# A change to a kernel

A Trainium2 kernel in raw Bass. Each change is traced through the code before it is run; then its result is given, and at the end why.

## The inputs

From the reference program:

~~~python
kernel_name = 'mk_gnn_resnorm_d1_gnn_r8_62d724'
~~~

The reference program's inputs, by name, type and shape:

~~~text
x: float32 [8192, 256]
src: int32 [131072]
dst: int32 [131072]
edge_attr_64: float32 [131072, 64]
L0_gnn_w_e: float32 [64, 256]
L0_gnn_b_e: float32 [256]
L0_gnn_w1: float32 [256, 256]
L0_gnn_b1: float32 [256]
L0_gnn_w2: float32 [256, 256]
L0_gnn_b2: float32 [256]
L0_gnn_bn1_g: float32 [256]
L0_gnn_bn1_b: float32 [256]
L0_gnn_in_w: float32 [768, 256]
L0_gnn_in_b: float32 [768]
L0_gnn_out_w: float32 [256, 256]
L0_gnn_out_b: float32 [256]
L0_gnn_bn2_g: float32 [256]
L0_gnn_bn2_b: float32 [256]
L0_gnn_m_w1: float32 [256, 512]
L0_gnn_m_b1: float32 [512]
L0_gnn_m_w2: float32 [512, 256]
L0_gnn_m_b2: float32 [256]
L0_gnn_bn3_g: float32 [256]
L0_gnn_bn3_b: float32 [256]
~~~

## The kernel

This version passes the check below. Parts that the changes do not touch are left out, as marked.

~~~python
from contextlib import ExitStack
import concourse.bass as bass
from concourse import mybir
fp32 = mybir.dt.float32
i32 = mybir.dt.int32
ALU = mybir.AluOpType
ACT = mybir.ActivationFunctionType
AX = mybir.AxisListType
N, C, E, ED = 8192, 256, 131072, 64
H, NPG = 4, 32
DH = C // H
CC = C // 128
P = 128
TG = 8
GE = TG * P
NG = E // GE
PG = TG // 2
NP = NG * PG
IT = 32
GI = NG // IT
TI = GI * PG // 2
ND = NP // 2
NB = N // IT
NX = 7
NM = 8
NEA = 3
AHEAD = 3
SLACK = 1
BN_SCALE = 1.0 / (1.0 + 1e-5) ** 0.5
LN_EPS = 1e-5
PER = N // NG
SUB = 4
TS = TG // SUB
W = P // SUB
GW = 2 * NPG
FULL = 512
NJ = N // FULL
RB = FULL // P
V_INB, V_B1, V_B2, V_G1, V_A1, V_OB, V_G2, V_A2, V_MB1, V_MB2, V_G3, V_A3 = (
    0, 6, 8, 10, 12, 14, 16, 18, 20, 24, 26, 28)
NV = 30
NXT, NOT = 3, 2
ROWS, LOADED = 2 * P, 16
SP_ROWS, SP_TURNS, SP_LEAD = 8, 242, 9
ACT_ROWS, ACT_CYCLE, ACT_LEAD = 3, 83, 6
SCALE_TURN, FOLD_TURN, BIAS_TURN = 9, 11, 12
HEADS = {"q": (0, 1), "k": (2, 3), "sc": (4, 6), "soft": (5, 7), "v": (8, 9), "av": (11, 13)}
HEADS_EARLY = {"q": (0, 1), "k": (2, 3), "sc": (4, 5), "soft": (5, 6), "v": (7, 8), "av": (9, 10)}
def heads_base(J):
    return max(16 * J - 12, 12 * J)
BLOCKS = [(FULL * J, FULL) for J in range(12)] + [
    (6144 + 256 * n, 256) for n in range(6)] + [(7680 + 128 * n, 128) for n in range(4)]
NODES = {"w1": (0, 1), "B": (3, 5), "z": (4, 6), "m1": (7, 8, 9, 10), "m2": (11, 13),
         "T": (14, 15), "log": (15, 16), "y": (16, 17), "xn": (8, 9), "out": (17, 18)}
NODES_256 = {"w1": (0,), "B": (1,), "z": (2,), "m1": (2, 3), "m2": (4,), "T": (5,), "log": (6,),
             "y": (7,), "xn": (2,), "out": (8,)}
FIRST_256 = {12: 211, 13: 217, 14: 223, 15: 229, 16: 235, 17: 243}
NODES_128 = {
    18: {"w1": (247,), "B": (248,), "z": (249,), "m1": (249,), "m2": (250,), "T": (251,),
         "log": (252,), "y": (253,), "xn": (247,), "out": (254,)},
    19: {"w1": (250,), "B": (251,), "z": (252,), "m1": (252,), "m2": (253,), "T": (254,),
         "log": (255,), "y": (256,), "xn": (), "out": (257,)},
    20: {"w1": (254,), "B": (255,), "z": (256,), "m1": (256,), "m2": (257,), "T": (258,),
         "log": (259,), "y": (260,), "xn": (252,), "out": (261,)},
    21: {"w1": (256,), "B": (257,), "z": (258,), "m1": (258,), "m2": (259,), "T": (260,),
         "log": (260,), "y": (261,), "xn": (), "out": (262,)},
}
LASTB = 21
SUMS = {2 * n + 1: n for n in range(NG)}
TURNS = 264
CHUNKS = {"w1": CC, "B": CC, "m1": 2 * CC, "m2": CC}
def sp_turn(i):
    return 1 + i * SP_TURNS // (SP_ROWS * ROWS)
def act_turn(i):
    return 3 + i // ROWS * ACT_CYCLE + i % ROWS * (ACT_CYCLE - ACT_LEAD - 1) // ROWS
FETCHED = [2 * (sp_turn(ROWS * (n + 1) - 1) + SP_LEAD) + 1 for n in range(SP_ROWS)]
FETCHED += [2 * (act_turn(ROWS * (n + 1) - 1) + ACT_LEAD) for n in range(ACT_ROWS)]
GATHERED = [q for q in range(NP) if q not in FETCHED]
def uses(b, stage):
    w = BLOCKS[b][1]
    if stage == "T":
        return max(1, w // 256)
    return max(1, CHUNKS[stage] * w // FULL)
def before(b, stage):
    return sum(uses(n, stage) for n in range(b))
def chunks(b, stage, use):
    w = BLOCKS[b][1]
    per = CHUNKS[stage] // uses(b, stage)
    return [(per * use + n, slice(n * w, (n + 1) * w)) for n in range(per)]
def nodes_in(turn, stages):
    found = []
    for b in range(len(BLOCKS)):
        if b < 12:
            plan, base = NODES, 16 * b + 19
        elif b < 18:
            plan, base = NODES_256, FIRST_256[b]
        else:
            plan, base = NODES_128[b], 0
        found += [(b, s, n) for s in stages for n, at in enumerate(plan[s]) if base + at == turn]
    return found
def heads_in(turn, stages):
    found = []
    for J in range(NJ):
        plan = HEADS_EARLY if J < 3 else HEADS
        found += [(J, s, n) for s in stages for n, at in enumerate(plan[s])
                  if heads_base(J) + at == turn]
    return found
def covering(first, last):
    return max(b for b, (n0, w) in enumerate(BLOCKS) if n0 < last and n0 + w > first)
def stores_before(unit):
    return sum(2 if 256 * u >= 7680 else 1 for u in range(unit % 2, unit, 2))
class Kept:
    pass
def gnn_layer(nc, t, out):
    k = Kept()
    k.t, k.out = t, out
    k.sum_dram = nc.dram_tensor("sum_dram", (N, C), fp32, kind="Internal").ap()
    k.oT_dram = nc.dram_tensor("oT_dram", (IT, P, CC, NB), fp32, kind="Internal").ap()
    with ExitStack() as ctx:
        def sb(name, shape, dt=fp32):
            return ctx.enter_context(nc.sbuf_tensor(name, shape, dt))
        k.bank = [ctx.enter_context(nc.psum_tensor(f"bank{n}", [P, 512], fp32)) for n in range(8)]
        k.EA, k.G = k.bank[0:4], k.bank[4]
        k.X = k.bank[5:8]
        k.XA, k.XN, k.KB = k.X
# ... lines 126 to 138 left out
        k.iwT, k.owT = sb("iwT", [P, CC, 3 * C]), sb("owT", [P, CC, C])
        k.w1, k.w2 = sb("w1", [P, CC, C]), sb("w2", [P, CC, C])
        k.m1, k.m2 = sb("m1", [P, CC, 2 * C]), sb("m2", [P, 4, C])
# ... lines 142 to 156 left out
        k.oT = sb("oT", [P, NOT, CC, FULL])
        k.h1, k.o = sb("h1", [P, CC, FULL]), sb("o", [P, CC, FULL])
        k.z, k.h2 = sb("z", [P, CC, FULL]), sb("h2", [P, 4, FULL])
        k.xn = sb("xn", [P, 2, 2, C])
# ... lines 161 to 168 left out
def program(nc, k):
    t, EA, G, KB = k.t, k.EA, k.G, k.KB
    aggT, ident, vecT, s12 = k.aggT, k.ident, k.vecT, k.s12
    xg, ea, msg, onehot = k.xg, k.ea, k.msg, k.onehot
    with ExitStack() as ctx:
        def sem(name):
            return ctx.enter_context(nc.semaphore(name))
# ... lines 176 to 197 left out
        s_sc, s_dif, s_exp, s_prob, s_soft = (sem(n) for n in (
            "s_scores", "s_scores_shifted", "s_exp", "s_probs", "s_softmax_chain"))
        s_av, s_oc = sem("s_attention_out"), sem("s_attention_out_copied")
        s_ost = [sem(f"s_oT_stored_{n}") for n in range(NOT)]
        s_p1, s_h1, s_p2, s_o, s_z = (sem(n) for n in ("s_w1_product", "s_h1", "s_w2_product",
                                                       "s_out_made", "s_z"))
        s_p3, s_h2, s_p4, s_yT, s_t = (sem(n) for n in (
            "s_m1_product", "s_h2", "s_m2_product", "s_yT", "s_y_transposed"))
        s_xn = [sem(f"s_x_rows_{n}") for n in range(2)]
        s_r, s_st, s_mv, s_log, s_root, s_rs, s_y = (sem(n) for n in (
            "s_row", "s_stats", "s_variance", "s_log_variance", "s_root", "s_rstd_chain", "s_y"))
        s_out = [sem(f"s_out_stored_{n}") for n in range(2)]
        s_go = sem("s_general_go")
        g = General(sem)
        block = ctx.enter_context(nc.Block())
        x_blocks = t["x"].rearrange("(i b p) c -> i p b c", b=2, p=P)
        def cols(b):
            w = BLOCKS[b][1]
            at = 0 if w == FULL else b % 2 * 256
            return slice(at, at + w)
        def part(b):
            n0, w = BLOCKS[b]
            return n0 // FULL, slice(n0 % FULL, n0 % FULL + w)
        def rows(b, use):
            n0, w = BLOCKS[b]
            first = n0 % 256 // P
            return n0 // 256 + use, slice(first, first + min(w, 256) // P)
        def bank(b, stage):
            if b == LASTB:
                return EA[("w1", "B", "m1", "m2", "T").index(stage) % 4]
            return k.XA if b in (18, 20) else k.XN
        def row_buffer(n):
            return n % 2 if n < SP_ROWS else 2
        def load_rows(n, i, engine):
            at = (n % (P * LOADED // ROWS)) * (ROWS // LOADED) + i // LOADED
            col = n // (P * LOADED // ROWS) * LOADED
            _, of = nc.values_load_multi_w_load_instructions(
                k.of_rows[at:at + 1, col:col + LOADED], engines=(engine,), min_val=0, max_val=N - 1,
                skip_runtime_bounds_check_because="src holds numbers of rows of x")
            return of
        @block.sync
        def _(sp):
            of_row = [()]
            def fetch_row(n, i):
                if n == 0 and i == 0:
                    sp.wait_ge(s_of_rows, 16)
                if n >= 2 and i == 0:
                    sp.wait_ge(s_seed, FETCHED[n - 2] + 1)
                if i % LOADED == 0:
                    of_row[0] = load_rows(n, i, mybir.EngineType.SP)
                two, e = i // P, i % P
                sp.dma_start(k.rows[e:e + 1, row_buffer(n), two * C:(two + 1) * C],
                             t["x"][bass.ds(of_row[0][i % LOADED], 1), :]
                             ).then_inc(s_row[n][two], 16)
            def load_ea(n):
                if n >= NEA:
                    sp.wait_ge(s_prod, 2 * (n - NEA) + 2)
                sp.dma_start(ea[:, n % NEA, :], t["ea"][n, :, :]).then_inc(s_ea[n % NEA], 16)
            def load_xT(J):
                if J >= NXT:
                    last = covering((J - NXT) * FULL, (J - NXT + 1) * FULL)
                    sp.wait_ge(s_o, before(last + 1, "B"))
                for two in range(2):
                    sp.dma_start(k.xT[:, J % NXT, :, two * NB:(two + 1) * NB],
                                 t["xT"][2 * J + two, :, :, :]).then_inc(s_xT[J % NXT], 16)
            def preload(i):
                if i >= 2:
                    sp.wait_ge(s_pre[i % 2], 16 * (i // 2))
                sp.dma_start(aggT[:, :, i * NB:(i + 1) * NB],
                             t["xT"][i, :, :, :]).then_inc(s_pre[i % 2], 16)
# ... lines 268 to 277 left out
            for turn in range(TURNS):
                i, p = turn // TI, turn % TI
                if turn % 2 == 1 and turn // 2 + 2 < NG:
                    load_ea(turn // 2 + 2)
                if p == 3 and i + AHEAD < IT:
                    preload(i + AHEAD)
                if turn in (2, 12):
                    load_xT(1 if turn == 2 else 2)
                if turn % 16 == 13 and NXT <= (turn + 19) // 16 < NJ:
                    load_xT((turn + 19) // 16)
                for J, _, pair in heads_in(turn - 1, ("av",)):
                    sp.wait_ge(s_oc, 2 * J + pair + 1)
                    sp.dma_start(k.oT_dram[2 * J + pair, :, :, :],
                                 k.oT[:, J % NOT, :, pair * NB:(pair + 1) * NB]
                                 ).then_inc(s_ost[J % NOT], 16)
                for b, stage, use in nodes_in(turn, ("out", "xn")):
                    unit, sub = rows(b, use)
                    if stage == "out":
                        row = BLOCKS[b][0] + use * 256
                        count = (sub.stop - sub.start) * P
                        sp.wait_ge(s_y, before(b, "T") + use + 1)
                        sp.dma_start(k.out[row:row + count, :].rearrange("(b p) c -> p b c", p=P),
                                     k.y[:, unit % 2, sub, :]).then_inc(s_out[unit % 2], 16)
                    else:
                        if unit < 2:
                            sp.wait_ge(s_scaled, 1)
                        else:
                            sp.wait_ge(s_out[unit % 2], 16 * stores_before(unit))
                        sp.dma_start(k.xn[:, unit % 2, :, :], x_blocks[unit, :, :, :]
                                     ).then_inc(s_xn[unit % 2], 16)
                for row in range(SP_ROWS * ROWS):
                    if sp_turn(row) == turn:
                        fetch_row(row // ROWS, row % ROWS)
            def stored():
                for n in range(2):
                    sp.wait_ge(s_out[n], 16 * stores_before(IT + n))
                for n in range(NOT):
                    sp.wait_ge(s_ost[n], 16 * (IT // NOT))
            with sp.If(sp.value_load(k.bad_i[0:1, 0:1], min_val=0, max_val=1) > 0):
                stored()
# ... lines 318 to 321 left out
        def _(pool):
# ... lines 323 to 327 left out
            nc.gpsimd.iota(k.iota[:, :], [[1, W]], base=0, channel_multiplier=0,
                           allow_small_or_imprecise_dtypes=True).then_inc(s_ident, 1)
            nc.gpsimd.iota(k.even[:, :], [[1, 1]], base=0, channel_multiplier=PER,
                           allow_small_or_imprecise_dtypes=True).then_inc(s_ident, 1)
            for slot, q in enumerate(GATHERED):
                if slot == 0:
# ... lines 334 to 349 left out
        def _(act):
# ... lines 351 to 355 left out
            act.dma_start(k.gammas[:, :, :], t["gammas"]).then_inc(s_gam, 16)
            act.dma_start(k.owT[:, :, :], t["out_w"]).then_inc(s_ow, 16)
            act.dma_start(k.w1[:, :, :], t["w1"]).then_inc(s_w1, 16)
            act.dma_start(k.w2[:, :, :], t["w2"]).then_inc(s_w2, 16)
            act.dma_start(k.m1[:, :, :], t["m1"]).then_inc(s_m1, 16)
            act.dma_start(k.m2[:, :, :], t["m2"]).then_inc(s_m2, 16)
            of_row = [()]
            def fetch_row(n, i):
                if n == SP_ROWS and i == 0:
                    act.wait_ge(s_of_rows, 16)
                if n > SP_ROWS and i == 0:
                    act.wait_ge(s_seed, FETCHED[n - 1] + 1)
                if i % LOADED == 0:
                    of_row[0] = load_rows(n, i, mybir.EngineType.Activation)
                two, e = i // P, i % P
                act.dma_start(k.rows[e:e + 1, row_buffer(n), two * C:(two + 1) * C],
                              t["x"][bass.ds(of_row[0][i % LOADED], 1), :]
                              ).then_inc(s_row[n][two], 16)
            def message(q):
                act.wait_ge(s_prod, q // 2 + 1)
                nc.scalar.activation(msg[:, q % NM, :], EA[q % 4][:, :], ACT.Relu
                                     ).then_inc(s_msg, 1)
            def copy_agg(n):
                act.wait_ge(s_seg, n + 1)
                nc.scalar.copy(k.agg[:, :], G[:, 0:C]).then_inc(s_agg, 1)
            def attention(J, stage, n):
                X = k.XA
# ... lines 383 to 407 left out
                if stage == "av":
                    act.wait_ge(s_av, 2 * J + n + 1)
                    if J >= NOT and n == 0:
                        act.wait_ge(s_ost[J % NOT], 32 * (J // NOT))
                    nc.scalar.copy(k.oT[:, J % NOT, :, n * NB:(n + 1) * NB],
                                   X[:, :].rearrange("p (c n) -> p c n", c=CC)).then_inc(s_oc, 1)
            def node(b, stage, use):
                at = cols(b)
                if stage == "w1":
                    act.wait_ge(s_p1, before(b, "w1") + use + 1)
                    for c, of in chunks(b, "w1", use):
                        ins = nc.scalar.activation(k.h1[:, c, at], bank(b, "w1")[:, of], ACT.Relu,
                                                   bias=vecT[:, V_B1 + c:V_B1 + c + 1])
                    ins.then_inc(s_h1, 1)
                if stage == "z":
                    act.wait_ge(s_o, before(b, "B") + use + 1)
                    if b == 0 and use == 0:
                        act.wait_ge(s_bias, 1)
                    for c, _ in chunks(b, "B", use):
                        ins = nc.scalar.activation(k.z[:, c, at], k.o[:, c, at], ACT.Identity,
                                                   bias=k.c3[:, c:c + 1], scale=s12[:, 4 + c:5 + c])
                    ins.then_inc(s_z, 1)
                if stage == "m1":
                    act.wait_ge(s_p3, before(b, "m1") + use + 1)
                    for c, of in chunks(b, "m1", use):
                        ins = nc.scalar.activation(k.h2[:, c, at], bank(b, "m1")[:, of], ACT.Relu,
                                                   bias=k.mb1[:, c:c + 1])
                    ins.then_inc(s_h2, 1)
                if stage == "log":
                    v = before(b, "T") + use
                    _, sub = rows(b, use)
                    act.wait_ge(s_mv, v + 1)
                    nc.scalar.activation(k.logv[:, v % 2, sub], k.mv[:, v % 2, sub, 1], ACT.Ln,
                                         bias=k.eps[:, 0:1]).then_inc(s_log, 1)
                    act.wait_ge(s_log, v + 1)
                    nc.scalar.activation(k.root[:, v % 2, sub], k.logv[:, v % 2, sub], ACT.Exp,
                                         scale=-0.5).then_inc(s_root, 1)
# ... lines 445 to 461 left out
        def _(dve):
            made, soft = [0], [0]
            def step_of(ins):
                ins.then_inc(s_own, 1)
                made[0] += 1
            def settle():
                dve.wait_ge(s_own, made[0])
            def soft_of(ins):
                ins.then_inc(s_soft, 1)
                soft[0] += 1
            lo, hi, base, bad, span, off = (k.lohi[:, n, :] for n in range(6))
            even = k.even[:, 0:1].to_broadcast([P, SUB])
            X = k.XN
# ... lines 475 to 513 left out
            def weights(turn):
                if turn == SCALE_TURN:
                    dve.wait_ge(s_gam, 16)
                    dve.wait_ge(s_ow, 16)
                    dve.wait_ge(s_w2, 16)
                    dve.wait_ge(s_m2, 16)
                    for n, (w, blocks) in enumerate(((k.w2, CC), (k.owT, CC), (k.m2, 4))):
                        ins = nc.vector.scalar_tensor_tensor(
                            w[:, :, :], w[:, :, :], BN_SCALE,
                            k.gammas[:, n:n + 1, :].to_broadcast([P, blocks, C]),
                            ALU.mult, ALU.mult)
                    ins.then_inc(s_scaled, 1)
                    dve.wait_ge(s_vec, 16)
                    for n, v in enumerate((V_G1, V_G2, V_G3)):
                        ins = nc.vector.tensor_scalar(s12[:, 2 * n:2 * n + 2], vecT[:, v:v + 2],
                                                      BN_SCALE, None, ALU.mult)
                    step_of(ins)
                if turn == FOLD_TURN:
                    settle()
                    nc.vector.tensor_tensor(s12[:, 6:8], s12[:, 0:2], s12[:, 2:4], ALU.add)
                    nc.vector.tensor_tensor(k.c0[:, :], s12[:, 0:2], vecT[:, V_B2:V_B2 + 2],
                                            ALU.mult)
                    nc.vector.tensor_tensor(k.fold[:, :], s12[:, 2:4], vecT[:, V_OB:V_OB + 2],
                                            ALU.mult)
                    step_of(nc.vector.tensor_tensor(k.c3[:, :], vecT[:, V_A1:V_A1 + 2],
                                                    vecT[:, V_A2:V_A2 + 2], ALU.add))
                    settle()
                    step_of(nc.vector.tensor_tensor(k.c0[:, :], k.c0[:, :], k.fold[:, :], ALU.add))
                    settle()
                    step_of(nc.vector.tensor_tensor(k.c0[:, :], k.c0[:, :], k.c3[:, :], ALU.add))
                    settle()
                    dve.wait_ge(s_fold, 1)
                    nc.vector.tensor_tensor(k.c0[:, :], k.c0[:, :], X[:, 0:2], ALU.add
                                            ).then_inc(s_c0, 1)
                    dve.wait_ge(s_c0, 1)
                    step_of(nc.vector.tensor_tensor(k.c3[:, :], k.c0[:, :],
                                                    vecT[:, V_MB2:V_MB2 + 2], ALU.add))
                    settle()
                    step_of(nc.vector.tensor_tensor(k.c3[:, :], k.c3[:, :], s12[:, 4:6], ALU.mult))
                    settle()
                    nc.vector.tensor_tensor(k.c3[:, :], k.c3[:, :], vecT[:, V_A3:V_A3 + 2],
                                            ALU.add)
                if turn == BIAS_TURN:
                    dve.wait_ge(s_mc, 1)
                    nc.vector.tensor_tensor(k.mb1[:, :], X[:, 4:8], vecT[:, V_MB1:V_MB1 + 4],
                                            ALU.add).then_inc(s_bias, 1)
# ... lines 560 to 578 left out
            def make_onehot(n):
                if n >= 2:
                    dve.wait_ge(s_seg, n - 1)
                nc.vector.tensor_tensor(
                    onehot[:, n % 2, :, :],
                    KB[:, C:C + W].unsqueeze(1).to_broadcast([P, TG, W]),
                    k.rel[:, n, :].unsqueeze(2).to_broadcast([P, TG, W]),
                    ALU.is_equal).then_inc(s_oh, 1)
            def add_agg(n):
# ... lines 588 to 600 left out
                for sub in range(SUB):
# ... lines 602 to 604 left out
                    nc.vector.tensor_tensor(window, sums[:, :, sub * W:(sub + 1) * W], window,
                                            ALU.add
                                            ).then_inc(s_added if sub == SUB - 1 else s_part, 1)
            def attention(J, stage, n):
                quarter = [slice(m * NPG, (m + 1) * NPG) for m in range(P // NPG)]
# ... lines 610 to 624 left out
                if stage == "soft":
# ... lines 626 to 639 left out
                    ins.then_inc(s_prob, 1)
            def node(b, stage, use):
                at = cols(b)
                J, of_slab = part(b)
                if stage == "B":
                    dve.wait_ge(s_p2, before(b, "B") + use + 1)
                    for c, of in chunks(b, "B", use):
                        ins = nc.vector.scalar_tensor_tensor(
                            k.o[:, c, at], k.xT[:, J % NXT, c, of_slab], s12[:, 6 + c:7 + c],
                            bank(b, "B")[:, of], ALU.mult, ALU.add)
                    ins.then_inc(s_o, 1)
                if stage == "m2":
                    dve.wait_ge(s_p4, before(b, "m2") + use + 1)
                    if use == 0:
                        dve.wait_ge(s_z, before(b + 1, "B"))
                    for c, of in chunks(b, "m2", use):
                        ins = nc.vector.tensor_tensor(k.z[:, c, at], bank(b, "m2")[:, of],
                                                      k.z[:, c, at], ALU.add)
                    ins.then_inc(s_yT, 1)
                if stage not in ("T", "y"):
                    return
                unit, sub = rows(b, use)
                v, count = before(b, "T") + use, sub.stop - sub.start
                row = k.y[:, unit % 2, sub, :]
                stats, mv = k.stats[:, v % 2, sub, :], k.mv[:, v % 2, sub, :]
                if stage == "T":
                    dve.wait_ge(s_t, v + 1)
                    dve.wait_ge(s_xn[unit % 2], 16 * (unit // 2 + 1))
                    nc.vector.tensor_tensor(row, bank(b, "T")[:, 0:count * C].rearrange(
                        "p (b c) -> p b c", c=C), row, ALU.add).then_inc(s_r, 1)
                    dve.wait_ge(s_r, v + 1)
                    for n in range(count):
                        ins = nc.vector.bn_stats(stats[:, n, :], row[:, n, :])
                    ins.then_inc(s_st, 1)
                    dve.wait_ge(s_st, v + 1)
                    for n in range(count):
                        ins = nc.vector.bn_aggr(mv[:, n, :], stats[:, n, :])
                    ins.then_inc(s_mv, 1)
                if stage == "y":
                    root, fix, rstd = k.root[:, v % 2, sub], k.fix[:, sub], k.rstd[:, sub]
                    dve.wait_ge(s_root, v + 1)
                    nc.vector.scalar_tensor_tensor(fix, root, -0.5, root, ALU.mult, ALU.mult
                                                   ).then_inc(s_rs, 1)
                    dve.wait_ge(s_rs, 3 * v + 1)
                    nc.vector.scalar_tensor_tensor(fix, mv[:, :, 1], LN_EPS, fix, ALU.add, ALU.mult
                                                   ).then_inc(s_rs, 1)
                    dve.wait_ge(s_rs, 3 * v + 2)
                    nc.vector.scalar_tensor_tensor(rstd, fix, 1.5, root, ALU.add, ALU.mult
                                                   ).then_inc(s_rs, 1)
                    dve.wait_ge(s_rs, 3 * v + 3)
                    for n in range(count):
                        m = sub.start + n
                        ins = nc.vector.tensor_scalar(row[:, n, :], row[:, n, :], mv[:, n, 0:1],
                                                      k.rstd[:, m:m + 1], ALU.subtract, ALU.mult)
                    ins.then_inc(s_y, 1)
# ... lines 695 to 720 left out
        def _(pe):
            def product(to, blocks, stationary, moving, start=True, stop=True, skip=False):
                for c in range(blocks):
                    ins = nc.tensor.matmul(to, stationary(c), moving(c),
                                           start=start and c == 0, stop=stop and c == blocks - 1,
                                           skip_group_check=skip)
                return ins
            X = k.XN
# ... lines 729 to 741 left out
            pe.wait_ge(s_we, 16)
            def products(d):
                n, h = d // 2, d % 2
                if h == 0:
                    pe.wait_ge(s_ea[n % NEA], 16 * (n // NEA + 1))
                pe.wait_ge(s_seed, 2 * d + 2)
                for two in range(2):
                    for pair in range(2):
                        rows = slice(pair * ED, (pair + 1) * ED)
                        at = (2 * h + two) * P
                        ins = nc.tensor.matmul(EA[(2 * d + pair) % 4][:, two * C:(two + 1) * C],
                                               ea[rows, n % NEA, at:at + P], k.we[rows, :],
                                               start=False, stop=True,
                                               skip_group_check=True)
                ins.then_inc(s_prod, 1)
            def sum_group(n):
                pe.wait_ge(s_msg, PG * (n + 1))
                pe.wait_ge(s_oh, n + 1)
                if n:
                    pe.wait_ge(s_added, n)
                for tile in range(TS):
                    for sub in range(SUB):
                        at = sub * TS + tile
                        q, two = PG * n + at // 2, at % 2
                        ins = nc.tensor.matmul(G[sub * W:(sub + 1) * W, 0:C],
                                               onehot[:, n % 2, at, :],
                                               msg[:, q % NM, two * C:(two + 1) * C],
                                               start=tile == 0, stop=tile == TS - 1)
                ins.then_inc(s_seg, 1)
            def transpose_agg(n):
                pe.wait_ge(s_agg, n + 1)
                for c in range(CC):
                    ins = nc.tensor.transpose(G[:, c * P:(c + 1) * P],
                                              k.agg[:, c * P:(c + 1) * P], ident[:, :])
                ins.then_inc(s_aggT, 1)
            def weights(turn):
                if turn == FOLD_TURN:
                    pe.wait_ge(s_scaled, 1)
                    pe.wait_ge(s_vec, 16)
                    pe.wait_ge(s_spread, 1)
                    for b in range(CC):
                        ins = product(X[:, b:b + 1], CC,
                                      lambda c: k.owT[:, c, b * P:(b + 1) * P],
                                      lambda c: vecT[:, V_INB + 4 + c:V_INB + 5 + c])
                    ins.then_inc(s_fold, 1)
                if turn == BIAS_TURN:
                    pe.wait_ge(s_c0, 1)
                    pe.wait_ge(s_m1, 16)
                    for b in range(4):
                        ins = product(X[:, 4 + b:5 + b], CC,
                                      lambda c: k.m1[:, c, b * P:(b + 1) * P],
                                      lambda c: k.c0[:, c:c + 1])
                    ins.then_inc(s_mc, 1)
            def attention(J, stage, n):
                xT, XA = k.xT[:, J % NXT, :, :], k.XA
                if stage in ("q", "k"):
                    m = n if stage == "q" else 2 + n
                    if m == 0:
                        if J == 0:
                            pe.wait_ge(s_in, 16)
                        else:
                            pe.wait_ge(s_oc, 2 * J)
                        pe.wait_ge(s_xT[J % NXT], 32 * (J // NXT + 1))
                    else:
                        pe.wait_ge(s_qkc, 4 * J + m)
                    product(XA[:, :], CC, lambda c: k.iwT[:, c, m * P:(m + 1) * P],
                            lambda c: xT[:, c, :]).then_inc(s_qk, 1)
                if stage == "sc":
                    if n == 0:
# ... lines 811 to 824 left out
                if stage == "v":
# ... lines 826 to 829 left out
                    for b in range(2):
                        r = (2 * n + b) * P
                        ins = product(XA[:, b * C:(b + 1) * C], CC,
                                      lambda c: xT[:, c, r:r + P],
                                      lambda c: k.iwT[:, c, 2 * C:3 * C])
                    ins.then_inc(s_v, 1)
                if stage == "av":
                    if n == 0:
                        pe.wait_ge(s_vc, 2 * J + 2)
                    else:
                        pe.wait_ge(s_oc, 2 * J + 1)
                    pe.wait_ge(s_prob, 2 * J + n + 1)
                    for b in range(2):
                        for h in range(H):
                            at, col = DH * (h % 2), h // 2 * NB + b * P
                            ins = nc.tensor.matmul(XA[at:at + DH, col:col + P],
                                                   k.vn[:, 2 * n + b, h * DH:(h + 1) * DH],
                                                   k.probT[:, n, b * H + h, :],
                                                   start=True, stop=True)
                    ins.then_inc(s_av, 1)
            def node(b, stage, use):
                n0, w = BLOCKS[b]
                at, to = cols(b), bank(b, stage)
                J, of_slab = part(b)
                if stage == "w1":
                    if use:
                        pe.wait_ge(s_h1, before(b, "w1") + use)
                    else:
                        if b == 0:
                            pe.wait_ge(s_w1, 16)
                            pe.wait_ge(s_bias, 1)
                        elif b < 18:
                            pe.wait_ge(s_r, before(b, "T"))
                        elif b == 18:
                            pe.wait_ge(s_oc, 2 * NJ)
                        elif b < LASTB:
                            pe.wait_ge(s_r, before(b - 1, "T"))
                        pe.wait_ge(s_added, min((n0 + w) // PER + SLACK, NG))
                    for c, of in chunks(b, "w1", use):
                        ins = product(to[:, of], CC, lambda a: k.w1[:, a, c * P:(c + 1) * P],
                                      lambda a: aggT[:, a, n0:n0 + w])
                    ins.then_inc(s_p1, 1)
                if stage == "B":
                    early = b == LASTB
                    if use:
                        pe.wait_ge(s_o, before(b, "B") + use)
                    else:
                        pe.wait_ge(s_oc, (n0 + w + NB - 1) // NB)
                    if early:
                        for c, of in chunks(b, "B", use):
                            product(to[:, of], CC, lambda a: k.owT[:, a, c * P:(c + 1) * P],
                                    lambda a: k.oT[:, J % NOT, a, of_slab], start=c == 0,
                                    stop=False, skip=True)
                    if not use:
                        pe.wait_ge(s_h1, before(b + 1, "w1"))
                    for c, of in chunks(b, "B", use):
                        if not early:
                            product(to[:, of], CC, lambda a: k.owT[:, a, c * P:(c + 1) * P],
                                    lambda a: k.oT[:, J % NOT, a, of_slab], stop=False)
                        ins = product(to[:, of], CC, lambda a: k.w2[:, a, c * P:(c + 1) * P],
                                      lambda a: k.h1[:, a, at], start=False, skip=early)
                    ins.then_inc(s_p2, 1)
                if stage == "m1":
                    if use:
                        pe.wait_ge(s_h2, before(b, "m1") + use)
                    else:
                        pe.wait_ge(s_o, before(b + 1, "B"))
                    for c, of in chunks(b, "m1", use):
                        ins = product(to[:, of], CC, lambda a: k.m1[:, a, c * P:(c + 1) * P],
                                      lambda a: k.o[:, a, at])
                    ins.then_inc(s_p3, 1)
                if stage == "m2":
                    if use:
                        pe.wait_ge(s_yT, before(b, "m2") + use)
                    else:
                        pe.wait_ge(s_h2, before(b + 1, "m1"))
                    for c, of in chunks(b, "m2", use):
                        ins = product(to[:, of], 4, lambda a: k.m2[:, a, c * P:(c + 1) * P],
                                      lambda a: k.h2[:, a, at])
                    ins.then_inc(s_p4, 1)
                if stage == "T":
                    if use:
                        pe.wait_ge(s_r, before(b, "T") + use)
                    else:
                        pe.wait_ge(s_yT, before(b + 1, "m2"))
                    for n in range(min(w, 256) // P):
                        row = at.start + use * 256 + n * P
                        for c in range(CC):
                            ins = nc.tensor.transpose(to[:, n * C + c * P:n * C + (c + 1) * P],
                                                      k.z[:, c, row:row + P], ident[:, :])
                    ins.then_inc(s_t, 1)
            for turn in range(TURNS):
                if turn < ND:
                    products(turn)
                if turn - 1 in SUMS:
                    transpose_agg(SUMS[turn - 1])
                weights(turn)
                for J, stage, n in heads_in(turn, ("q", "k", "sc", "v", "av")):
                    attention(J, stage, n)
                for b, stage, use in nodes_in(turn, ("T", "m2", "m1", "B", "w1")):
                    node(b, stage, use)
                if turn in SUMS:
                    sum_group(SUMS[turn])
            with pe.If(pe.value_load(k.bad_i[0:1, 0:1], min_val=0, max_val=1) > 0):
                pe.wait_ge(s_go, 1)
                general_tensor(nc, k, g, pe)
class General:
    TILES, BLOCKS = E // P, N // P
    def __init__(self, sem):
        self.init, self.load, self.x, self.rows, self.store = (sem(n) for n in (
            "s_init", "s_tile_loaded", "s_x_rows_g", "s_sum_rows", "s_rows_stored"))
        self.below, self.we, self.dst, self.T, self.featT, self.prod = (sem(n) for n in (
            "s_below", "s_we_g", "s_dst_cast", "s_tile_transposed", "s_featT", "s_product"))
        self.msg, self.sum, self.new, self.chain, self.free = (sem(n) for n in (
            "s_msg", "s_summed", "s_rows_new", "s_general_chain", "s_tile_free"))
        self.turn, self.block, self.blockT, self.placed, self.wl = (sem(n) for n in (
# ... lines 946 to 951 left out
        self.log, self.root = sem("s_g_log"), sem("s_g_root")
    @staticmethod
    def buffers(k):
        b = Kept()
        rows = k.xg
        b.rows_x, b.rows_s, b.msg = rows[:, 0, 0:C], rows[:, 0, C:2 * C], rows[:, 1, 0:C]
        b.block_rows, b.we = rows[:, 1, C:2 * C], rows[:, 2, 0:C]
        b.same, b.same_low = rows[:, 2, C:C + P], rows[:, 2, C + P:C + 2 * P]
        b.below, b.feat, b.featT = rows[:, 3, 0:P], rows[:, 3, P:P + ED], rows[:, 3, 2 * P:3 * P]
        b.dst_f, b.to_f, b.earlier = (rows[:, 4, n:n + 1] for n in range(3))
        b.src_i, b.dst_i, b.to_i = (k.dst_g[:, n:n + 1] for n in range(3))
        return b
# ... lines 964 to 974 left out
        for to, of in ((b.src_i, t["src"]), (b.dst_i, t["dst"])):
# ... lines 976 to 996 left out
def general_pool(nc, k, g, pool):
# ... lines 998 to 1004 left out
    with pool.Fori(0, g.TILES) as n:
# ... lines 1006 to 1013 left out
        pool.indirect_dma_start(k.sum_dram[:, :], bass.IndirectOffsetOnAxis(b.to_i, 0),
                                b.rows_s, None, bounds_check=N - 1,
                                oob_is_err=False).then_inc(g.store, 16)
        pool.wait_ge(g.store, 16 * n + 16)
        pool.sem_inc(g.free, 1)
def general_scalar(nc, k, g, act):
    b, X = General.buffers(k), k.X
    with act.Fori(0, g.TILES) as n:
        act.wait_ge(g.T, n + 1)
        nc.scalar.copy(b.featT[0:ED, :], k.bank[0][0:ED, 0:P]).then_inc(g.featT, 1)
    with act.Fori(0, IT) as j:
        act.wait_ge(g.p1, j + 1)
# ... lines 1026 to 1040 left out
        nc.scalar.activation(k.logv[:, 0, :], k.mv[:, 0, :, 1], ACT.Ln, bias=k.eps[:, 0:1]
                             ).then_inc(g.log, 1)
        act.wait_ge(g.log, j + 1)
        nc.scalar.activation(k.root[:, 0, :], k.logv[:, 0, :], ACT.Exp, scale=-0.5).then_inc(g.root, 1)
def general_vector(nc, k, g, dve):
    b, X, bank = General.buffers(k), k.X, k.bank
# ... lines 1047 to 1050 left out
    with dve.Fori(0, g.TILES) as n:
# ... lines 1052 to 1060 left out
        dve.wait_ge(g.chain, 4 * n + 2)
        nc.vector.tensor_reduce(b.earlier, b.same_low, AX.X, ALU.max).then_inc(g.chain, 1)
        dve.wait_ge(g.chain, 4 * n + 3)
        nc.vector.scalar_tensor_tensor(b.to_f, b.earlier, float(N), b.dst_f, ALU.mult, ALU.add
# ... lines 1065 to 1068 left out
        dve.wait_ge(g.x, 16 * n + 16)
        nc.vector.tensor_tensor(b.msg, bank[2][:, 0:C], b.rows_x, ALU.add).then_inc(g.msg, 1)
        dve.wait_ge(g.msg, 2 * n + 1)
        nc.vector.tensor_scalar(b.msg, b.msg, 0.0, None, ALU.max).then_inc(g.msg, 1)
        dve.wait_ge(g.sum, n + 1)
        dve.wait_ge(g.rows, 16 * n + 16)
        nc.vector.tensor_tensor(b.rows_s, bank[3][:, 0:C], b.rows_s, ALU.add).then_inc(g.new, 1)
    dve.sem_inc(g.placed, 1)
    with dve.Fori(0, g.BLOCKS) as n:
# ... lines 1078 to 1119 left out
def general_tensor(nc, k, g, pe):
    b, X, bank, ident = General.buffers(k), k.X, k.bank, k.ident
    pe.wait_ge(g.we, 32)
    pe.wait_ge(g.wl, 2)
    with pe.Fori(0, g.TILES) as n:
        pe.wait_ge(g.dst, n + 1)
        nc.tensor.transpose(bank[1][:, 0:P], b.dst_f.to_broadcast([P, P]), ident[:, :])
        nc.tensor.transpose(bank[0][0:ED, 0:P], b.feat, ident[:, :]).then_inc(g.T, 1)
        pe.wait_ge(g.featT, n + 1)
        nc.tensor.matmul(bank[2][:, 0:C], b.featT, b.we, start=True, stop=True
                         ).then_inc(g.prod, 1)
        pe.wait_ge(g.msg, 2 * n + 2)
        nc.tensor.matmul(bank[3][:, 0:C], b.same, b.msg, start=True, stop=True).then_inc(g.sum, 1)
    with pe.Fori(0, g.BLOCKS) as n:
        pe.wait_ge(g.block, 16 * n + 16)
        pe.wait_ge(g.placed, n + 1)
        for c in range(CC):
            ins = nc.tensor.transpose(bank[0][:, c * P:(c + 1) * P],
                                      b.block_rows[:, c * P:(c + 1) * P], ident[:, :])
        ins.then_inc(g.blockT, 1)
    def product(to, blocks, stationary, moving, start=True, stop=True):
        for c in range(blocks):
            ins = nc.tensor.matmul(to, stationary(c), moving(c), start=start and c == 0,
                                   stop=stop and c == blocks - 1)
        return ins
    pe.wait_ge(g.placed, g.BLOCKS + 1)
    with pe.Fori(0, IT) as j:
        pe.wait_ge(g.nl, 48 * j + 48)
        pe.sem_inc(g.turn, 1)
        for n in range(CC):
            ins = product(X[2][:, n * NB:(n + 1) * NB], CC,
                          lambda c: k.w1[:, c, n * P:(n + 1) * P],
                          lambda c: k.aggT[:, c, bass.ds(j * NB, NB)])
        ins.then_inc(g.p1, 1)
        pe.wait_ge(g.h1, j + 1)
        pe.sem_inc(g.turn, 1)
        for n in range(CC):
            to = X[1][:, n * NB:(n + 1) * NB]
            product(to, CC, lambda c: k.owT[:, c, n * P:(n + 1) * P],
                    lambda c: k.oT[:, 0, c, 0:NB], stop=False)
            ins = product(to, CC, lambda c: k.w2[:, c, n * P:(n + 1) * P],
                          lambda c: k.h1[:, c, 0:NB], start=False)
        ins.then_inc(g.p2, 1)
        pe.wait_ge(g.o, j + 1)
        pe.sem_inc(g.turn, 1)
        for n in range(4):
            ins = product(X[n // 2][:, n % 2 * NB:(n % 2 + 1) * NB], CC,
                          lambda c: k.m1[:, c, n * P:(n + 1) * P], lambda c: k.o[:, c, 0:NB])
        ins.then_inc(g.p3, 1)
        pe.wait_ge(g.h2, j + 1)
        pe.wait_ge(g.z, j + 1)
        pe.sem_inc(g.turn, 1)
        for n in range(2):
            row = slice(n * P, (n + 1) * P)
            to = X[2][:, n * C:(n + 1) * C]
            product(to, 4, lambda c: k.h2[:, c, row], lambda c: k.m2[:, c, :], stop=False)
            for c in range(CC):
                ins = nc.tensor.matmul(to[:, c * P:(c + 1) * P], k.z[:, c, row], ident[:, :],
                                       start=False, stop=c == CC - 1)
        ins.then_inc(g.p4, 1)
def kernel(**inputs):
# ... lines 1181 to 1184 left out
    def w(name):
        return np.asarray(inputs["L0_gnn_" + name])
    def by_row(a):
        return a.reshape(-1, P, a.shape[-1]).transpose(1, 0, 2)
# ... lines 1189 to 1211 left out
    for name, a in laid.items():
        a = np.ascontiguousarray(a)
        arrays[f"in_{name}_dram"] = a
        t[name] = nc.dram_tensor(f"in_{name}_dram", a.shape, _mybir.dt.from_np(a.dtype),
                                 kind="ExternalInput").ap()
    out = nc.dram_tensor("out_0_dram", (N, C), fp32, kind="ExternalOutput").ap()
# ... lines 1218 to 1221 left out
~~~

## The check

Each version is built for the chip and then run in the instruction-level simulator with its race detector on. The run must end, and the outputs must be finite and agree with the reference within bounds. A version can fail by a data race, a semaphore race, a deadlock, NaN or inf, wrong values, a read of memory that it has not written, or a refusal by the build. The simulator fills memory that was never written with NaN and refuses most reads of bytes that still belong to an earlier tile. The race detector takes semaphore waits and drains, with what follows from them, as order. Queue order serves between TensorE's matmuls and transposes, except in the row-tile case below; on another engine it does not order a compute instruction's write after an earlier compute instruction's read, whatever the distance. It also counts as data races, when nothing orders them, two engines on one PSUM bank and 32-partition quadrant, reads included; two matmuls from different row tiles of one tiling mode into one bank and quadrant; and two Pool instructions in which different Q7 cores both read or both write the same 16 partitions, the cores being counted from each operand's start partition. A wait on an engine's compute instruction covers its earlier compute instructions. Most reads of SBUF or PSUM bytes last written under another tensor's name are refused, padding included.

## Change 1, to the kernel above

~~~diff
--- before.py
+++ after.py
@@ -49,25 +49,31 @@
 def heads_base(J):
     return max(16 * J - 12, 12 * J)
 BLOCKS = [(FULL * J, FULL) for J in range(12)] + [
-    (6144 + 256 * n, 256) for n in range(6)] + [(7680 + 128 * n, 128) for n in range(4)]
+    (6144 + 256 * n, 256) for n in range(6)] + [(7680, 128), (7808, 128)] + [
+    (7936 + 64 * n, 64) for n in range(4)]
 NODES = {"w1": (0, 1), "B": (3, 5), "z": (4, 6), "m1": (7, 8, 9, 10), "m2": (11, 13),
          "T": (14, 15), "log": (15, 16), "y": (16, 17), "xn": (8, 9), "out": (17, 18)}
 NODES_256 = {"w1": (0,), "B": (1,), "z": (2,), "m1": (2, 3), "m2": (4,), "T": (5,), "log": (6,),
              "y": (7,), "xn": (2,), "out": (8,)}
 FIRST_256 = {12: 211, 13: 217, 14: 223, 15: 229, 16: 235, 17: 243}
-NODES_128 = {
+NODES_LAST = {
     18: {"w1": (247,), "B": (248,), "z": (249,), "m1": (249,), "m2": (250,), "T": (251,),
          "log": (252,), "y": (253,), "xn": (247,), "out": (254,)},
     19: {"w1": (250,), "B": (251,), "z": (252,), "m1": (252,), "m2": (253,), "T": (254,),
-         "log": (255,), "y": (256,), "xn": (), "out": (257,)},
-    20: {"w1": (254,), "B": (255,), "z": (256,), "m1": (256,), "m2": (257,), "T": (258,),
-         "log": (259,), "y": (260,), "xn": (252,), "out": (261,)},
-    21: {"w1": (256,), "B": (257,), "z": (258,), "m1": (258,), "m2": (259,), "T": (260,),
-         "log": (260,), "y": (261,), "xn": (), "out": (262,)},
+         "log": (256,), "y": (257,), "xn": (), "out": (258,)},
+    20: {"w1": (252,), "B": (253,), "z": (254,), "m1": (256,), "m2": (257,), "T": (),
+         "log": (), "y": (), "xn": (252,), "out": ()},
+    21: {"w1": (255,), "B": (255,), "z": (256,), "m1": (259,), "m2": (259,), "T": (261,),
+         "log": (262,), "y": (264,), "xn": (), "out": (265,)},
+    22: {"w1": (257,), "B": (258,), "z": (258,), "m1": (259,), "m2": (260,), "T": (),
+         "log": (), "y": (), "xn": (), "out": ()},
+    23: {"w1": (257,), "B": (258,), "z": (258,), "m1": (259,), "m2": (262,), "T": (263,),
+         "log": (264,), "y": (265,), "xn": (), "out": (266,)},
 }
-LASTB = 21
+LAST_TURN = 254
+AFTER = 22
 SUMS = {2 * n + 1: n for n in range(NG)}
-TURNS = 264
+TURNS = 268
 CHUNKS = {"w1": CC, "B": CC, "m1": 2 * CC, "m2": CC}
 def sp_turn(i):
     return 1 + i * SP_TURNS // (SP_ROWS * ROWS)
@@ -79,7 +85,7 @@
 def uses(b, stage):
     w = BLOCKS[b][1]
     if stage == "T":
-        return max(1, w // 256)
+        return 0 if b in (20, 22) else max(1, w // 256)
     return max(1, CHUNKS[stage] * w // FULL)
 def before(b, stage):
     return sum(uses(n, stage) for n in range(b))
@@ -95,7 +101,7 @@
         elif b < 18:
             plan, base = NODES_256, FIRST_256[b]
         else:
-            plan, base = NODES_128[b], 0
+            plan, base = NODES_LAST[b], 0
         found += [(b, s, n) for s in stages for n, at in enumerate(plan[s]) if base + at == turn]
     return found
 def heads_in(turn, stages):
@@ -214,6 +220,8 @@
         def cols(b):
             w = BLOCKS[b][1]
             at = 0 if w == FULL else b % 2 * 256
+            if b >= 20:
+                at = (b - 20) // 2 * 256 + b % 2 * 64
             return slice(at, at + w)
         def part(b):
             n0, w = BLOCKS[b]
@@ -221,10 +229,12 @@
         def rows(b, use):
             n0, w = BLOCKS[b]
             first = n0 % 256 // P
-            return n0 // 256 + use, slice(first, first + min(w, 256) // P)
+            return n0 // 256 + use, slice(first, first + max(min(w, 256), P) // P)
         def bank(b, stage):
-            if b == LASTB:
-                return EA[("w1", "B", "m1", "m2", "T").index(stage) % 4]
+            if b == AFTER:
+                return EA[("w1", "B", "m1", "m2").index(stage)]
+            if b == AFTER + 1:
+                return {"w1": KB, "B": k.XA, "m1": G, "m2": EA[0], "T": KB}[stage]
             return k.XA if b in (18, 20) else k.XN
         def row_buffer(n):
             return n % 2 if n < SP_ROWS else 2
@@ -293,7 +303,7 @@
                 for b, stage, use in nodes_in(turn, ("out", "xn")):
                     unit, sub = rows(b, use)
                     if stage == "out":
-                        row = BLOCKS[b][0] + use * 256
+                        row = BLOCKS[b][0] // P * P + use * 256
                         count = (sub.stop - sub.start) * P
                         sp.wait_ge(s_y, before(b, "T") + use + 1)
                         sp.dma_start(k.out[row:row + count, :].rearrange("(b p) c -> p b c", p=P),
@@ -849,7 +859,7 @@
                     ins.then_inc(s_av, 1)
             def node(b, stage, use):
                 n0, w = BLOCKS[b]
-                at, to = cols(b), bank(b, stage)
+                at, to = cols(b), bank(b, "B" if stage == "A" else stage)
                 J, of_slab = part(b)
                 if stage == "w1":
                     if use:
@@ -862,25 +872,28 @@
                             pe.wait_ge(s_r, before(b, "T"))
                         elif b == 18:
                             pe.wait_ge(s_oc, 2 * NJ)
-                        elif b < LASTB:
+                        elif b < AFTER:
                             pe.wait_ge(s_r, before(b - 1, "T"))
                         pe.wait_ge(s_added, min((n0 + w) // PER + SLACK, NG))
                     for c, of in chunks(b, "w1", use):
                         ins = product(to[:, of], CC, lambda a: k.w1[:, a, c * P:(c + 1) * P],
                                       lambda a: aggT[:, a, n0:n0 + w])
                     ins.then_inc(s_p1, 1)
+                if stage == "A":
+                    pe.wait_ge(s_oc, 2 * NJ)
+                    if b == AFTER + 1:
+                        pe.wait_ge(s_yT, before(21, "m2"))
+                    for c, of in chunks(b, "B", use):
+                        product(bank(b, "B")[:, of], CC,
+                                lambda a: k.owT[:, a, c * P:(c + 1) * P],
+                                lambda a: k.oT[:, J % NOT, a, of_slab], start=c == 0,
+                                stop=False, skip=True)
                 if stage == "B":
-                    early = b == LASTB
+                    early = b >= AFTER
                     if use:
                         pe.wait_ge(s_o, before(b, "B") + use)
                     else:
                         pe.wait_ge(s_oc, (n0 + w + NB - 1) // NB)
-                    if early:
-                        for c, of in chunks(b, "B", use):
-                            product(to[:, of], CC, lambda a: k.owT[:, a, c * P:(c + 1) * P],
-                                    lambda a: k.oT[:, J % NOT, a, of_slab], start=c == 0,
-                                    stop=False, skip=True)
-                    if not use:
                         pe.wait_ge(s_h1, before(b + 1, "w1"))
                     for c, of in chunks(b, "B", use):
                         if not early:
@@ -912,15 +925,14 @@
                         pe.wait_ge(s_r, before(b, "T") + use)
                     else:
                         pe.wait_ge(s_yT, before(b + 1, "m2"))
-                    for n in range(min(w, 256) // P):
-                        row = at.start + use * 256 + n * P
+                    for n in range(max(min(w, 256), P) // P):
+                        row = at.start // P * P + use * 256 + n * P
                         for c in range(CC):
                             ins = nc.tensor.transpose(to[:, n * C + c * P:n * C + (c + 1) * P],
                                                       k.z[:, c, row:row + P], ident[:, :])
                     ins.then_inc(s_t, 1)
-            for turn in range(TURNS):
-                if turn < ND:
-                    products(turn)
+            for turn in range(LAST_TURN):
+                products(turn)
                 if turn - 1 in SUMS:
                     transpose_agg(SUMS[turn - 1])
                 weights(turn)
@@ -930,6 +942,30 @@
                     node(b, stage, use)
                 if turn in SUMS:
                     sum_group(SUMS[turn])
+            products(ND - 2)
+            transpose_agg(NG - 2)
+            node(19, "T", 0)
+            products(ND - 1)
+            node(20, "m1", 0)
+            node(21, "w1", 0)
+            sum_group(NG - 1)
+            node(21, "B", 0)
+            transpose_agg(NG - 1)
+            node(20, "m2", 0)
+            node(22, "A", 0)
+            node(22, "w1", 0)
+            node(23, "w1", 0)
+            node(23, "A", 0)
+            node(22, "B", 0)
+            node(23, "B", 0)
+            node(21, "m1", 0)
+            node(22, "m1", 0)
+            node(23, "m1", 0)
+            node(21, "m2", 0)
+            node(22, "m2", 0)
+            node(21, "T", 0)
+            node(23, "m2", 0)
+            node(23, "T", 0)
             with pe.If(pe.value_load(k.bad_i[0:1, 0:1], min_val=0, max_val=1) > 0):
                 pe.wait_ge(s_go, 1)
                 general_tensor(nc, k, g, pe)
~~~

### Trace

1. Hunks, in order.
- `BLOCKS`: the last two 128-blocks become four 64-blocks: b20 7936, b21 8000, b22 8064, b23 8128.
- `NODES_LAST`, `LAST_TURN = 254`, `AFTER = 22`, `TURNS = 268`: new turns for all engines.
- `uses`: "T" is 0 for b20 and b22, which moves s_t, s_r, s_y and s_mv counts.
- `cols`: b20 0:64, b21 64:128, b22 256:320, b23 320:384 of h1, o, z, h2.
- `rows`: at least one 128-row sub-block.
- `bank`: b22 uses EA[0..3]; b23 uses KB, XA, G, EA[0], KB; b21 falls to XN.
- SP "out": row rounded down to 128.
- PE `node`: new stage "A" (waits s_oc, s_yT); the w1 wait on s_r now covers b < 22.
- PE "T": rows rounded to 128.
- PE loop ends at 254, followed by a hand-written tail.

2. Counts. `before(18, ·)`: w1 24+6 = 30, B 30, m1 48+12 = 60, m2 30, T 30. Each later block adds 1 for w1, B, m1, m2, so before(b) is 30+(b-18), and m1 60+(b-18). For T: b18 30, b19 31, b20 32, b21 32, b22 33, b23 33. `stores_before(33)` still counts two stores for unit 31, and b21 (row 7936, sub 0:1) and b23 (row 8064, sub 1:2) supply them. NG = 128, ND = 256, PER = 64.

3. Does the PE cover every stage? The loop up to turn 253 holds b18 w1..T, b19 w1, B, m1, m2, b20 w1 (252) and B (253), `sum_group(126)` at 253, `transpose_agg(125)` at 252. The tail adds products 254, 255, transposes 126, 127, sum 127 and the remaining stages. Each semaphore's increments stay in block order: w1 20,21,22,23; B 21,22,23; m1 20..23; m2 20..23; T 19,21,23.

4. Deadlock? The turn loops of ACT and DVE are left out, so their order within a turn is not known; the order across turns follows `nodes_in`. b21 w1 waits `s_added` ≥ min(8064//64+1,128) = 127, met after `transpose_agg(126)`, which precedes it in the tail. b22 and b23 w1 need 128, and both follow `transpose_agg(127)`. b21 w1 waits s_r ≥ before(20,"T") = 32, the DVE read of b19 T (turn 254), and `node(19,"T")` is earlier. b23 "A" waits s_yT ≥ 33, the DVE m2 of b20 (turn 257), after `node(20,"m2")` on PE. ACT runs b21 z (256) and b20 m1 (256) after b21 w1 (255), yet PE b21 B needs only s_h1 ≥ 34. The printed waits close no cycle.

5. Bank XA (b18, b20, b23 B). b20 w1 waits s_r ≥ before(19,"T") = 31, the read of b18 T. B waits s_h1, m1 waits s_o, m2 waits s_h2: each covers the previous reader. b23 "A" waits s_yT ≥ 33, which follows the DVE read of b20 m2 from XA. No other matmul enters XA between "A" and "B" of b23.

6. Accumulation in "A". Chunks are c0 at 0:64 and c1 at 64:128, with `start=c == 0`. The Trainium skill, "PSUM — Partial Sum Buffer", states that a first matmul clears the bits of the whole bank and that later groups on disjoint columns overwrite where bits are clear. So c1 overwrites, and "B" with `start=False` adds to both. b22 uses EA[1], b23 XA; b22 w1 starts in EA[0], b23 w1 in KB, so neither clears those bits.

7. Bank XN (b19, b21). b21 w1 is ordered by s_r ≥ 32, B by s_h1 ≥ 34, m1 by s_o ≥ 34, m2 by s_h2 ≥ 64, T by s_yT ≥ before(22,"m2") = 34. That wait also covers z columns 0:128 from b20 and b21.

8. EA banks. `sum_group(127)` waits s_msg ≥ 512, so all ACT message reads finish before b22 writes EA[0..3]. b23 m2 writes EA[0] after s_h2 ≥ 66, which follows ACT's read of b22 w1 on the same engine.

9. KB as b23 w1 and T. `make_onehot` reads `KB[:, C:C + W]` on DVE; `sum_group(127)` waits s_oh ≥ 128, which orders the PE write at KB 0:128 after the last such read. T of b23 waits s_yT ≥ 36, later than ACT's w1 read through s_h1 ≥ 36. The general path uses X[2] after `s_go`; other KB users lie in left-out lines.

10. G as b23 m1 (4 chunks of 64, 256 columns). b22 w1 waits s_added ≥ 128, the last increment of `add_agg(127)`. `transpose_agg(127)` waited s_agg, covering ACT's `copy_agg` read. G is free by then.

11. SBUF column reuse, which `cols` changes. b18 has 0:128, b19 256:384. Does b20 (0:64) overwrite live b18 data? PE b20 w1 waits s_r ≥ 31, so all of b18's chain through T is finished before ACT writes h1, and b21 likewise. Does b22 (256:320) overwrite b19 data? ACT writes h1 after s_p1 of b22, which on PE comes after b19's B, m1, m2 and T; the check counts a wait on a compute instruction as covering its engine's earlier compute instructions. That also orders o, z and h2 writes against PE reads. DVE's b19 m2 write of z precedes T19 through s_yT. ACT's b19 z read of o 256:384 against DVE's b22 write of o: DVE itself waited s_z ≥ 32 at b19 m2, earlier in its queue. b23 follows the same chain. T of b23 reads z 256:384 (`row = 320 // 128 * 128 = 256`), both halves covered by s_yT ≥ 36.

12. z wait in m2: `dve.wait_ge(s_z, before(b + 1, "B"))` gives 33..36, and ACT increments in block order (z turns 254, 256, 258, 258).

13. Stats slots. v is 31 (b19), 32 (b21), 33 (b23), with slot v%2 and sub 1:2, 0:1, 1:2. b23 shares `mv[:,1,1:2]`, `stats`, `root` with b19. b19's y (257) precedes b23's T (263) on DVE, and queue order alone does not order a write after a read. SP's "out" waits are not on this path, but DVE's b21 T waits `s_r` ≥ 33 on its own later instruction, which covers b19's y. ACT's `root` write for b23 waits s_mv ≥ 34, which covers it too. `fix` and `rstd` sub 1:2 are covered likewise. At b21, slot 0 sub 0:1 was b18's, whose y ran at 253, covered by the s_r wait at b19 T. DVE T23 (263) precedes y21 (264) on disjoint slots; s_rs counts 96.. then 99.. stay in order.

14. xn for unit 31 loads at turn 252 after s_out[1] ≥ 16·`stores_before(31)` = 240; b17's store is at turn 251. DVE waits s_xn[1] ≥ 256. oT for J = 15 is covered by s_oc ≥ 32.

15. No printed line shows an unordered access, a wrong count or a cycle. The riskiest new access is b23's w1 write into KB, closed against `make_onehot`'s reads by `pe.wait_ge(s_oh, n + 1)` in `sum_group(127)`; next is G, closed by s_added ≥ 128. The residual risk is the left-out turn loops and KB readers. The version is expected to pass.

Verdict before the run: it passes the check (chance of passing: 66 in 100).

### Result

The version passed the check. It also gave the right result on a Trainium2 chip.

## Why change 1 passed

A near version failed with a data race:

~~~text
PsumBankConflict: PSUM bank conflict (core 0): Activation READ(bank0) and the earlier PE WRITE(bank0) both use PSUM bank 0, partitions 0-31, and nothing orders them: the earlier instruction is PE instruction #3841 and engine Activation is only synchronized with PE instructions through #3837.
Prior Instruction I-39141 :  PE Matmult out=[dt.float32@bank0_set+320:[[512, 128], [1, 64]]] in=[dt.float32@aggT_set+16320:[[16384, 128], [1, 64]], dt.float32@w1_set+384:[[512, 128], [1, 128]]] start_tensor_calc=False stop_tensor_calc=True tile_size=(128, 128) tile_position=(0, 0)  update:S[s_w1_product]++1
[cut]
~~~

From that version to this one:

~~~diff
--- before.py
+++ after.py
@@ -93,6 +93,5 @@
     w = BLOCKS[b][1]
     per = CHUNKS[stage] // uses(b, stage)
-    first = 256 if b == AFTER + 1 and stage != "B" else 0
-    return [(per * use + n, slice(first + n * w, first + (n + 1) * w)) for n in range(per)]
+    return [(per * use + n, slice(n * w, (n + 1) * w)) for n in range(per)]
 def nodes_in(turn, stages):
     found = []
@@ -233,7 +232,9 @@
             return n0 // 256 + use, slice(first, first + max(min(w, 256), P) // P)
         def bank(b, stage):
-            if b >= AFTER and (b, stage) != (AFTER + 1, "B"):
-                return EA[("w1", "B", "m1", "m2", "T").index(stage) % 4]
-            return k.XA if b in (18, 20, AFTER + 1) else k.XN
+            if b == AFTER:
+                return EA[("w1", "B", "m1", "m2").index(stage)]
+            if b == AFTER + 1:
+                return {"w1": KB, "B": k.XA, "m1": G, "m2": EA[0], "T": KB}[stage]
+            return k.XA if b in (18, 20) else k.XN
         def row_buffer(n):
             return n % 2 if n < SP_ROWS else 2
~~~

The riskiest place is the PSUM bank of b23, whose stages the PE tail issues right behind those of b22: `node(22, "w1", 0)` then `node(23, "w1", 0)`, with no wait on ACT between them.

The near version's `bank` sent both w1 products to EA[0] and separated them by columns only, with `first = 256`. The message names b23's write and an ACT read of the same bank. The PE write increments `s_w1_product` and lands at `bank0_set+320`, which is 256 + 64, chunk 1. It reads `aggT_set+16320`, which is 8192 + 8128, b23's nodes. The line of ACT's read is cut, but the counts fix it as b22's w1 activation: the message reads of EA[0] end before `sum_group(127)`, and this read waits s_p1 ≥ 35, which covers b22's product (#3837) but not b23's four matmuls ending at #3841.

The rule stands in the message and in the Trainium skill, "PSUM — Partial Sum Buffer": two engines on one bank and quadrant collide even on disjoint columns, so PSUM is guarded by bank, not by address. The near version on a chip: not run.

The line `{"w1": KB, "B": k.XA, "m1": G, "m2": EA[0], "T": KB}[stage]` gives b23 a bank other than b22's in each stage. Its one reuse, EA[0] for m2, follows s_h2 ≥ 66, an increment later on ACT than b22's w1 read. KB and G are freed by s_added ≥ 128.

The trace in hindsight. Steps 8 to 10 decided it: b23's banks differ from b22's, EA[0] is reused only after s_h2 ≥ 66, KB and G after s_added ≥ 128. The trace closed each bank but never named the back-to-back pair b22/b23 as the reason for separate banks. Step 4 rested on the left-out ACT and DVE turn loops, step 9 on left-out KB users, step 10 on the partly left-out `add_agg`. The passing run settles these doubts: it ended, with no race reported.

To carry over. When a change issues two blocks' matmuls back to back on TensorE, check for each one whether ScalarE or VectorE may still be reading the same PSUM bank for the other block; separate columns of one bank give no protection, while another bank or quadrant does, or order from semaphore waits and drains, with what follows from them.
